# A change to a kernel

A Trainium2 kernel in raw Bass. Each change is traced through the code before it is run; then its result is given, and at the end why.

## The inputs

From the reference program:

~~~python
kernel_name = 'mk_decoder_postln_d2_seqx_r8_5334b3'
~~~

The reference program's inputs, by name, type and shape:

~~~text
x: float32 [16, 128, 256]
ctx_2048: float32 [16, 128, 256]
L0_attn_W: float32 [512, 256]
L0_attn_b: float32 [512]
L0_xattn_ssm_kernel: float32 [16, 256]
L0_xattn_D: float32 [16]
L0_ffn_select_weight: float32 [8, 256, 8]
L0_ffn_select_mean_diff: float32 [8, 256]
L0_ffn_imp_center: float32 [8]
L0_ffn_imp_slope: float32 [8]
L0_ffn_lora_update: float32 [8, 256, 8]
L0_ffn_lora_degen: float32 [8, 256, 8]
L0_ffn_bias_w: float32 [8, 256]
L0_ffn_debias_w: float32 [8, 256]
L1_attn_Wq: float32 [256, 256]
L1_attn_Wk: float32 [64, 256]
L1_attn_Wv: float32 [64, 256]
L1_attn_Wo: float32 [256, 256]
L1_xattn_ln_w: float32 [256]
L1_xattn_ln_b: float32 [256]
L1_xattn_wq: float32 [2048, 256]
L1_xattn_wq_scale: float32 []
L1_xattn_q_in_scale: float32 [256]
L1_xattn_wqx: float32 [2048, 256]
L1_xattn_wqx_scale: float32 []
L1_xattn_qx_in_scale: float32 [256]
L1_xattn_wk: float32 [1024, 256]
L1_xattn_wk_scale: float32 []
L1_xattn_k_in_scale: float32 [256]
L1_xattn_wv: float32 [1024, 256]
L1_xattn_wv_scale: float32 []
L1_xattn_v_in_scale: float32 [256]
L1_xattn_w_kv_x: float32 [2048, 256]
L1_xattn_qln_w: float32 [128]
L1_xattn_qln_b: float32 [128]
L1_xattn_kln_w: float32 [128]
L1_xattn_kln_b: float32 [128]
L1_xattn_qxln_w: float32 [128]
L1_xattn_qxln_b: float32 [128]
L1_xattn_kxln_w: float32 [128]
L1_xattn_kxln_b: float32 [128]
L1_xattn_wproj: float32 [256, 4096]
L1_xattn_proj_w_scale: float32 []
L1_xattn_proj_in_scale: float32 []
L1_xattn_proj_smooth: float32 [4096]
L1_ffn_w_gate: float32 [256, 8]
L1_ffn_w1: float32 [8, 256, 512]
L1_ffn_w3: float32 [8, 256, 512]
L1_ffn_w2: float32 [8, 512, 256]
~~~

## The kernel

This version passes the check below. Parts that the changes do not touch are left out, as marked.

~~~python
import numpy as np
import concourse.bass as bass
from concourse import mybir
from contextlib import ExitStack
F32, F32R, BF16 = mybir.dt.float32, mybir.dt.float32r, mybir.dt.bfloat16
I32, U16 = mybir.dt.int32, mybir.dt.uint16
ACT = mybir.ActivationFunctionType
ALU = mybir.AluOpType
AX = mybir.AxisListType
B, S, C = 16, 128, 256
P = 128
CB = C // P
TOK = B * S
W512 = 512
NTG = TOK // W512
# ... lines 16 to 22 left out
HQ, HKV, HD = 16, 4, 16
G, D = 8, 128
UW = 4 * D
PAIRS = G // 2
PIECES = 2 * CB
FP8_MAX = 448.0
FP8_MIN_NORMAL = 2.0 ** -6
ROUND = 1.5 * 2.0 ** 20
E, I = 8, 512
IB = I // P
SOFTCAP = 30.0
PIECE = 2
UP_PIECES = 2 * E // PIECE
# ... lines 36 to 41 stand in the diff
                  ("kxw", 1), ("kxb", 1), ("lnw", 2), ("lnb", 2), ("sq", 2), ("sk", 2), ("sv", 2),
                  ("sqx", 2), ("smooth", 32), ("wsq", 1), ("wsk", 1), ("wsv", 1), ("wsqx", 1),
                  ("pin", 1), ("pw", 1), ("dskip", CH), ("center", NE0), ("slope", NE0)):
    SMALL[_name] = (_at, _at + _n)
    _at += _n
NSMALL = _at
class Links:
    def __init__(self, eng, sem):
        self.eng, self.sem, self.base, self.n, self.i, self.per = eng, sem, 0, 0, None, 0
# ... lines 51 to 55 left out
    def __call__(self, ins):
        ins.then_inc(self.sem, 1)
        self.n += 1
        at = self.base + self.n
        self.eng.wait_ge(self.sem, at if self.i is None else self.i * self.per + at)
# ... lines 61 to 66 left out
def skewed(eng, outer, per, stages, peel=1):
    def step(b, g, i=None, j=0):
        for stage, lag in stages:
            at, back = (g - lag) % per, -((g - lag) // per)
# ... lines 71 to 88 left out
def build(nc, io, stop=99):
    ctx = ExitStack()
    with ctx:
        held = []
        def sem(name):
            held.append(nc.alloc_semaphore(name=name))
            return held[-1]
        def layer(f, *a, **k):
            f(*a, **k, **args)
# ... lines 98 to 105 stand in the diff
        row_stats = sbuf(ctx, "row_stats", [P, B, 6], F32)
        ps = [ctx.enter_context(nc.psum_tensor(f"ps{i}", [P, W512], F32)) for i in range(8)]
        def col(name, k=0):
            a = SMALL[name][0] + k
            return small[:, a:a + 1]
        def cols(name):
            return small[:, slice(*SMALL[name])]
        if stop > 4:
            io["rows_x"] = nc.dram_tensor("rows_x", (TOK + P, C), F32, kind="Internal").ap()
            io["sums"] = nc.dram_tensor("sums", (TOK + P, C), F32, kind="Internal").ap()
        if stop > 3:
# ... lines 117 to 124 stand in the diff
                routed = RoutedWeights(routed_ctx, sbuf, nc)
                layer(front_layer, routed)
                quant = Quant(routed_ctx, sbuf) if stop > 3 else None
                with ExitStack() as causal_ctx:
                    causal = CausalWeights(causal_ctx, sbuf, nc) if stop > 2 else None
                    if stop > 2:
                        layer(routed_layer, routed, causal)
                    if stop > 3:
                        layer(causal_layer, causal, row_stats, quant)
# ... lines 134 to 140 stand in the diff
            layer(gate_layer, experts)
            layer(moe_layer, experts)
            return
        out_done = sem("out_done")
# ... lines 145 to 149 left out
class RowNorm:
    def __init__(self, tag, shared, falling, pairs, ctx, sem, sbuf, X, XT, ps, ident):
        self.shared, self.falling, self.pairs, self.X, self.XT, self.ps, self.ident = shared, falling, pairs, X, XT, ps, ident
        self.row_stats = sbuf(ctx, tag + "_row_stats", [P, B, 6], F32)
# ... lines 154 to 173 left out
    def statistics(self, dve, b):
        if b % 2 == 0:
            dve.wait_ge(self.turned, b // 2 + 1)
        dve.bn_stats(self.row_stats[:, b, :], self.tile(b)).then_inc(self.rows, 1)
    def moments(self, dve, b):
        dve.wait_ge(self.rows, b + 1)
        dve.bn_aggr(self.mean_var[:, b, :], self.row_stats[:, b, :]).then_inc(self.means, 1)
# ... lines 181 to 186 left out
    def fallen_by_act(self, act, tg):
        g = self.group(tg)
        act.wait_ge(self.means, 4 * tg + 4)
        act.activation(self.fall[:, g], self.mean_var[:, g, 0], ACT.Copy, scale=-1.0).then_inc(self.falls, 1)
# ... lines 191 to 204 left out
    def normed_by_dve(self, dve, tg):
        for b in self.dve_rows(tg):
            dve.tensor_scalar(self.X[:, b, :], self.tile(b), self.mean_var[:, b, 0:1], self.rstd[:, b:b + 1],
                              ALU.subtract, ALU.mult).then_inc(self.by_dve, 1)
    def normed_by_act(self, act, tg):
        act.wait_ge(self.shifts, tg + 1)
        for b in self.act_rows(tg):
            act.activation(self.X[:, b, :], self.tile(b), ACT.Identity, bias=self.shift[:, b:b + 1],
                           scale=self.rstd[:, b:b + 1]).then_inc(self.by_act, 1)
# ... lines 214 to 231 left out
class Centring:
    def __init__(self, ctx, sem, sbuf):
        self.raw = sbuf(ctx, "raw_weights", [P, 2 * PAIRS, PIECES, UW], F32)
# ... lines 235 to 243 left out
    def folds(self, act, col, cols):
        for j, (si, sw) in enumerate((("sq", "wsq"), ("sk", "wsk"), ("sv", "wsv"), ("sqx", "wsqx"))):
            act.activation(self.fold[:, j, :], cols(si), ACT.Copy, scale=col(sw)).then_inc(self.folded, 1)
        act.wait_ge(self.folded, 4)
    def weight(self, act, io, w):
        heads = [(i, h) for i in range(PIECES) for h in range(4 if i < CB else 2)]
        cross, raw, total = w // PAIRS, self.raw, self.total
        act.wait_ge(self.loaded[w], 16)
        for i, h in heads:
            x = raw[:, w, i, h * D:(h + 1) * D]
            j = 1 if i >= CB else 3 if cross else 0
            scale = 1.0 if cross and i >= CB else self.fold[:, j, i % CB:i % CB + 1]
            act.activation(x, x, ACT.Copy, scale=scale, accum_out=total[:, w % 2, i, h:h + 1]).then_inc(self.summed, 1)
        for i in range(CB, PIECES):
            if not cross:
                x = raw[:, w, i, 2 * D:UW]
                act.activation(x, x, ACT.Copy, scale=self.fold[:, 2, i % CB:i % CB + 1]).then_inc(self.shifted, 1)
        act.wait_ge(self.summed, len(heads) * (w + 1))
        act.activation(total[:, w % 2, 0:CB, :], total[:, w % 2, 0:CB, :], ACT.Copy, scale=-1.0 / D).then_inc(self.means, 1)
# ... lines 263 to 269 left out
        act.dma_start(io["centred"][w, :, :, :], raw[:, w, :, :]).then_inc(self.stored, 16)
def front_layer(routed, nc, io, sem, sbuf, X, XT, small, ident, ps, col, cols):
    UNITS, RING, AHEAD = 2 * CH, 8, 3
    ctx = ExitStack()
    with ctx:
# ... lines 275 to 287 left out
        n0 = RowNorm("n0", (0, 1), (1, 2, 3), ((4, 5), (6, 7), (0, 1), (4, 5)), ctx, sem, sbuf, X, XT, ps, ident)
        n1 = RowNorm("n1", (2, 3), (0, 1), ((0, 1), (4, 5), (2, 3), (6, 7)), ctx, sem, sbuf, X, XT, ps, ident)
        centring = Centring(ctx, sem, sbuf)
        d_x, d_w, d_small, d_tz, d_ct = [sem(f"a_dx{k}") for k in range(NTG)], sem("a_dw"), sem("a_dsmall"), sem("a_dtz"), sem("a_dct")
# ... lines 292 to 303 left out
        with nc.Block() as block:
            @block.sync
            def _(sp):
                sp.dma_start(wa[:, :, :], io["wa"].rearrange("(k p) n -> p k n", p=P)).then_inc(d_w, 16)
                sp.dma_start(small[:, :], io["small"]).then_inc(d_small, 16)
# ... lines 309 to 317 left out
            def _(pe):
# ... lines 319 to 352 left out
                pe.wait_ge(s_act, 4 * (NTG - 1) + 2)
                summed(2)
                pe.wait_ge(s_act, 4 * NTG)
# ... lines 356 to 393 left out
            def _(act):
# ... lines 395 to 398 left out
                def evacuate(tg, ms):
                    if tg >= 2:
                        act.wait_ge(s_scan, 2 * (tg - 1))
                    for m in ms:
                        act.wait_ge(s_mm, 4 * tg + m + 1)
                        out = (gate if m < CB else val)[:, tg % 2, m % CB, :]
                        act.activation(out, ps[m][:, :], ACT.Sigmoid if m < CB else ACT.Tanh,
                                       bias=col("ab", m)).then_inc(s_act, 1)
# ... lines 407 to 670 left out
def routed_layer(weights, causal, nc, io, sem, sbuf, X, XT, small, ident, ps, col, cols):
    ctx = ExitStack()
    with ctx:
# ... lines 674 to 686 left out
        row_stats = sbuf(ctx, "c_row_stats", [P, B, 6], F32)
# ... lines 688 to 701 left out
        with nc.Block() as block:
# ... lines 703 to 771 left out
            def _(act):
# ... lines 773 to 780 left out
                def normed(g):
                    act.wait_ge(s_shift, g + 1)
                    for b in by_act(g):
                        act.activation(X[:, b, :], X[:, b, :], ACT.Identity, bias=shift[:, b:b + 1],
                                       scale=rstd[:, b:b + 1]).then_inc(s_by_act, 1)
# ... lines 786 to 800 left out
            def _(dve):
# ... lines 802 to 841 left out
                def residual(b):
# ... lines 843 to 908 left out
def causal_layer(held_weights, row_stats, quant, nc, io, sem, sbuf, X, XT, small, ident, ps, col, cols):
    ctx = ExitStack()
    with ctx:
# ... lines 912 to 915 left out
        side = sbuf(ctx, "side", [P, 2, HKV], F32)
# ... lines 917 to 925 left out
        weights = Weights("sw_", quant, 0, io, sem, sbuf, ctx)
        (s_side, s_mm, s_k, s_q, s_v, s_s, s_mx, s_ex, s_rc, s_pn, s_tp, s_cp, s_c, s_cc, s_o,
         s_x) = (sem("d_" + n) for n in ("side", "mm", "k", "q", "v", "s", "mx", "ex", "rc", "pn",
# ... lines 929 to 940 left out
        KEYS, VALUES = C, C + P
# ... lines 942 to 950 left out
        with nc.Block() as block:
# ... lines 952 to 956 left out
            def _(pool):
                def normalise(h):
# ... lines 959 to 1059 left out
            def _(act):
                act.wait_ge(own.zeroed, 3)
                def values(u):
# ... lines 1063 to 1066 left out
                    act.activation(v[:, u.b % 3, :, 0:P].rearrange("p r (h s) -> p r h s", h=HKV)[:, :, :, 0:HD],
                                   bP[:, VALUES:VALUES + HKV * HD].rearrange("p (h d) -> p h d", h=HKV).unsqueeze(1)
                                   .to_broadcast([P, 2, HKV, HD]), ACT.Copy).then_inc(s_v, 1)
                def exps(u):
# ... lines 1071 to 1084 left out
                def rows_scaled(u):
# ... lines 1086 to 1089 left out
                    act.activation(lnx[:, u.par, :], X[:, u.b, :], ACT.Copy, scale=second[:, u.b:u.b + 1]).then_inc(s_lnx, 1)
                batches([(values, 1), (rows_scaled, 5), (high, 1), (exps, 2)])
            @block.vector
            def _(dve):
# ... lines 1094 to 1096 left out
                dve.tensor_reduce(side1[:, :], side[:, :, :], AX.X, ALU.add).then_inc(s_side, 1)
# ... lines 1098 to 1138 left out
                def row_moments(u):
                    dve.wait_ge(s_row, u.b + 1)
                    dve.bn_aggr(mean_var[:, u.b, :], row_stats[:, u.b, :]).then_inc(s_mean, 1)
                def row_normed(u):
                    dve.wait_ge(s_first, u.b + 1)
                    dve.tensor_scalar(X[:, u.b, :], X[:, u.b, :], mean_var[:, u.b, 0:1], first[:, u.b:u.b + 1],
                                      ALU.subtract, ALU.mult).then_inc(s_normed, 1)
# ... lines 1146 to 1150 left out
                def residual(u):
                    dve.wait_ge(s_o, u.b + 1)
                    dve.tensor_tensor(X[:, u.b, :], X[:, u.b, :], bF[:, C:2 * C], ALU.add).then_inc(s_x, 1)
                def statistics(u):
                    dve.wait_ge(s_x, u.b + 1)
                    dve.bn_stats(row_stats[:, u.b, :], X[:, u.b, :]).then_inc(s_row, 1)
# ... lines 1157 to 1160 left out
class Weights:
    def __init__(self, tag, quant, first, io, sem, sbuf, ctx):
        self.quant, self.first, self.io = quant, first, io
# ... lines 1164 to 1169 left out
    def raw(self, w, i):
# ... lines 1171 to 1183 left out
    def high(self, act, w, i):
        act.wait_ge(self.d_w, 16 * (w - self.first) + 16)
        act.activation(self.quant.whi[:, w % 2, i // CB, i % CB, :], self.raw(w, i), ACT.Copy).then_inc(self.s_hi, 1)
    def low(self, pool, w, i):
        pool.wait_ge(self.s_hi, self.count(w, i))
        pool.tensor_tensor(self.quant.wlo[:, w % 2, i // CB, i % CB, :], self.raw(w, i),
                           self.quant.whi[:, w % 2, i // CB, i % CB, :].bitcast(F32), ALU.subtract).then_inc(self.s_lo, 1)
    def rows_high(self, act, w, i):
        act.wait_ge(self.d_p, 16 * (w - self.first) + 16)
        act.activation(self.quant.phi[:, w % 2, i, :, :], self.raw_rows(w, i), ACT.Copy).then_inc(self.s_phi, 1)
    def rows_low(self, pool, w, i):
        pool.wait_ge(self.s_phi, self.count(w, i, 2))
        pool.tensor_tensor(self.quant.plo[:, w % 2, i, :, :], self.raw_rows(w, i),
                           self.quant.phi[:, w % 2, i, :, :].bitcast(F32), ALU.subtract).then_inc(self.s_plo, 1)
class Quant:
    def __init__(self, ctx, sbuf):
        self.whi = sbuf(ctx, "whi", [P, 2, 2, CB, UW], F32R)
        self.wlo = sbuf(ctx, "wlo", [P, 2, 2, CB, UW], F32R)
        self.phi = sbuf(ctx, "phi", [P, 2, 2, 2, C], F32R)
        self.plo = sbuf(ctx, "plo", [P, 2, 2, 2, C], F32R)
        self.inv = sbuf(ctx, "inv", [P, 4, CB], F32)
# ... lines 1205 to 1207 left out
    def constants(self, dve, col, cols):
        for j, si in enumerate(("sq", "sk", "sv", "sqx")):
            dve.reciprocal(self.inv[:, j, :], cols(si))
        dve.reciprocal(self.invsm[:, :], cols("smooth"))
        dve.tensor_scalar(self.pscale[:, :], col("pin"), col("pw"), None, ALU.mult)
        for h, names in enumerate((("qw", "qb", "kw", "kb"), ("qxw", "qxb", "kxw", "kxb"))):
            for j, name in enumerate(names):
# ... lines 1215 to 1238 stand in the diff
        sem("e_" + n) for n in ("y", "clamp", "power", "magic", "signs", "z", "acted", "copied"))
    def code(n, q):
        return xq[:, n // CB, n % CB, q * W512:(q + 1) * W512]
    def bank(n, q):
        return ps[(n * TILES + q) % 8][:, :]
    with nc.Block() as block:
# ... lines 1245 to 1252 left out
        @block.tensor
        def _(pe):
            for _ in range(3):
                pe.matmul(ps[7][:, 0:2 * P], ident[:, :], ident[:, :].unsqueeze(1).to_broadcast([P, 2, P]), start=True, stop=True)
# ... lines 1257 to 1263 stand in the diff
                        pe.wait_ge(s_copied, (n - 2) * (TILES - BY_ACT) + q - BY_ACT + 1)
                    at = slice(q * W512, (q + 1) * W512)
                    pe.matmul(bank(n, q), plus[:, :], y[:, n % 3, at], start=True, stop=False)
                    pe.matmul(bank(n, q), plus[:, :], m[:, n % 2, at], start=False, stop=False)
                    pe.matmul(bank(n, q), minus[:, :], m[:, n % 2, at], start=False, stop=True).then_inc(s_z, 1)
        @block.scalar
        def _(act):
# ... lines 1271 to 1277 stand in the diff
            scaled(1)
            for n in range(N):
                if n + 2 < N:
                    scaled(n + 2)
                for q in range(BY_ACT):
                    act.wait_ge(s_z, n * TILES + q + 1)
                    act.activation(code(n, q), bank(n, q), ACT.Copy).then_inc(s_acted, 1)
            act.wait_ge(s_acted, N * BY_ACT)
        @block.vector
        def _(dve):
            def clamp(n, i):
                dve.wait_ge(s_y, n + 2 if n else i + 1)
                h = halves[i]
                dve.tensor_scalar(y[:, n % 3, h], y[:, n % 3, h], FP8_MAX, -FP8_MAX, ALU.min, ALU.max).then_inc(s_clamp, 1)
            def power(n, i):
                dve.wait_ge(s_clamp, 2 * n + i + 1)
                h = halves[i]
                dve.tensor_scalar(p2[:, n % 2, h].bitcast(U16), y[:, n % 3, h].bitcast(U16), 0x7F80, None,
                                  ALU.bitwise_and).then_inc(s_power, 1)
            def magic(n, i):
                if n >= 2:
                    dve.wait_ge(s_z, (n - 1) * TILES)
                dve.wait_ge(s_power, 2 * n + i + 1)
                h = halves[i]
                dve.tensor_scalar(m[:, n % 2, h], p2[:, n % 2, h], FP8_MIN_NORMAL, ROUND, ALU.max, ALU.mult
                                  ).then_inc(s_magic, 1)
# ... lines 1304 to 1313 left out
            def copied(n):
                for q in range(BY_ACT, TILES):
                    dve.wait_ge(s_z, n * TILES + q + 1)
                    dve.tensor_copy(code(n, q), bank(n, q)).then_inc(s_copied, 1)
            for n in range(N):
# ... lines 1319 to 1321 left out
            copied(N - 1)
            dve.wait_ge(s_copied, N * (TILES - BY_ACT))
class Pair:
    def __init__(self, n):
        self.n, self.w, self.b = n, n // B, n % B
        self.cross, self.p = divmod(self.w, PAIRS)
        self.slot, self.par, self.place = self.w % 2, n % 2, n % 4
        self.last = self.w == 2 * PAIRS - 1
def in_steps(stages):
    units = 2 * PAIRS * B
    for step in range(units + max(lag for _, lag in stages)):
# ... lines 1333 to 1339 stand in the diff
    UNITS = 2 * PAIRS * B
    SELF = PAIRS * B
    KEYS, VALUES, CROSS = 1, 2, 3
    CHI, CLO = 0, 1
    invsm, aff, pscale = quant.invsm, quant.aff, quant.pscale
    whi, wlo, phi, plo = quant.whi, quant.wlo, quant.phi, quant.plo
    with ctx:
        weights = Weights("aw_", quant, 1, io, sem, sbuf, ctx)
        raw = sbuf(ctx, "raw_context", [P, 4, CB, S], F32)
        w2_low = sbuf(ctx, "w2_rest", [P, 2 * I], F32R)
        w2_high = sbuf(ctx, "w2_top", [P, 2 * I], F32R)
        d_w2, s_w2_high, s_w2_low = (sem("u_w2_" + n) for n in ("loaded", "high", "low"))
        stat = sbuf(ctx, "stat", [P, 2, 18], F32)
        var = sbuf(ctx, "var", [P, 2, 6], F32)
# ... lines 1354 to 1360 stand in the diff
        qkt = sbuf(ctx, "qkt", [P, 2, HEADS + 2, S], F32)
        neg = sbuf(ctx, "neg_", [P, 2, HEADS], F32)
        pr = sbuf(ctx, "pr_", [P, 2, HEADS, S], F32)
        tot = sbuf(ctx, "tot", [P, 2, HEADS], F32)
        rec = sbuf(ctx, "rec_", [P, 2, HEADS], F32)
        y = sbuf(ctx, "y", [P, 2, HEADS * S], BF16)
        m = sbuf(ctx, "m", [P, 2, HEADS * S], BF16)
        t = sbuf(ctx, "t", [P, 2, HEADS * S], F32)
        z = sbuf(ctx, "z", [P, 2, HEADS * S], F32R)
        mean_var = sbuf(ctx, "row_mean_var", [P, B, 2], F32)
        spread = sbuf(ctx, "row_spread", [P, B], F32)
        scale, fall, shift = (sbuf(ctx, "row_" + n, [P, B], F32) for n in ("scale", "fall", "shift"))
# ... lines 1373 to 1385 stand in the diff
        def w2_half(u):
            return slice(0, I) if u.b == 3 else slice(I, 2 * I) if u.b == 13 else None
        def piece(u, first, every, count):
            i, off = divmod(u.b - first, every)
            return i if u.w + 1 < 2 * PAIRS and off == 0 and 0 <= i < count else None
        with nc.Block() as block:
            @block.sync
            def _(sp):
                def load_weights(u):
                    if piece(u, 1, 1, 1) is not None:
                        weights.load(sp, u.w + 1)
                        weights.load_rows(sp, u.w + 1)
                def load_w2(u):
                    if u.b != 0:
                        return
                    if u.w:
                        sp.wait_ge(w2_stored, 16 * 2 * u.w)
                    sp.dma_start(w2_low[:, :].bitcast(F32).rearrange("p (k n) -> p k n", k=IB),
                                 io["w2"][u.w, :, :].rearrange("(k p) n -> p k n", p=P)).then_inc(d_w2, 16)
                def store_w2(u):
# ... lines 1406 to 1408 left out
                    for name, part in (("w2_high", w2_high), ("w2_low", w2_low)):
                        sp.dma_start(io[name][u.w, :, :], part[:, :].bitcast(F32)).then_inc(w2_stored, 16)
                def load_context(u):
                    b = context(u, -2)
                    if b is None:
# ... lines 1414 to 1419 stand in the diff
                    if not u.last or u.b == B - 1:
                        return
                    sp.wait_ge(s_normed, u.b + 1)
                    for name in ("rows_x", "sums"):
                        sp.dma_start(io[name][u.b * S:(u.b + 1) * S, :], X[:, u.b, :]).then_inc(rows_stored, 16)
                in_steps([(load_w2, 0), (load_weights, 0), (load_context, 0), (store_w2, 0), (store_rows, 7)])
            @block.tensor
            def _(pe):
                pe.wait_ge(s_cst, 3)
                def queries(u):
                    if u.n >= 1:
# ... lines 1431 to 1436 stand in the diff
                        mm = pe.matmul(bQ[:, :], x[:, k, :], wlo[:, u.slot, 0, k, :], start=False, stop=(k == CB - 1))
                    mm.then_inc(s_q, 1)
                def keys_values(u):
                    if u.n >= 1:
# ... lines 1441 to 1451 left out
                    else:
                        for a, e, j in ((0, QW, KEYS), (QW, UW, VALUES)):
# ... lines 1454 to 1519 left out
                def keep_warm(u, count):
                    pe.wait_ge(s_qn, UNITS)
                    for _ in range(count):
                        pe.matmul(bQ[:, :], columns(CROSS, 0)[:, 0, :], whi[:, u.slot, 0, 0, :], start=True, stop=True)
                in_steps([(queries, 0), (keys_values, 0), (turn_p_warm, 3), (turn_q, 1), (turn_k, 1), (output, 5), (values, 3),
                          (scores, 1), (late_output, 5)])
                for _ in range(WARM_AT_END):
# ... lines 1527 to 1532 stand in the diff
                        return
                    act.wait_ge(d_c[b % 4], 16 * (b // 4) + 16)
                    act.wait_ge(s_kv, SELF - B + b + 1)
                    act.activation(columns(CHI, b), raw[:, b % 4, :, :], ACT.Copy).then_inc(s_chi, 1)
                def prepare(u):
                    i = piece(u, 5, 2, PIECES)
                    if i is not None:
# ... lines 1540 to 1543 left out
                    if i is not None:
# ... lines 1545 to 1548 left out
                    if part is not None:
                        act.wait_ge(d_w2, 16 * u.w + 16)
                        act.activation(w2_high[:, part], w2_low[:, part].bitcast(F32), ACT.Copy).then_inc(s_w2_high, 1)
                def turned_q(u):
# ... lines 1553 to 1556 left out
                    act.activation(qkt[:, u.par, 0:HEADS, :], bTQ[:, :].rearrange("p (h s) -> p h s", h=HEADS),
                                   ACT.Identity, bias=a[:, 1:2], scale=a[:, 0:1]).then_inc(s_qt, 1)
                def turned_k(u):
# ... lines 1560 to 1563 left out
                    act.activation(qkt[:, u.par, HEADS:HEADS + 2, :], bTK[:, 0:2 * S].rearrange("p (h s) -> p h s", h=2),
                                   ACT.Identity, bias=a[:, 3:4], scale=a[:, 2:3]).then_inc(s_kt, 1)
                def exps(u):
# ... lines 1567 to 1573 left out
                def turned_p(u):
# ... lines 1575 to 1577 left out
                    act.activation(pt[:, u.par, :], bR[:, :], ACT.Copy).then_inc(s_pt, 1)
                def scaled(u):
# ... lines 1580 to 1582 left out
                    for h in range(HEADS):
                        head = HEADS * u.w + h
                        ins = act.activation(y[:, u.par, h * S:(h + 1) * S], bO[:, h * S:(h + 1) * S], ACT.Copy,
                                             scale=invsm[:, head:head + 1])
                    ins.then_inc(s_y, 1)
                def row_normed(u):
                    if u.last and u.b < B - 1:
# ... lines 1590 to 1596 stand in the diff
            def _(pool):
                pool.memset(half[:, :], -0.5).then_inc(s_cst, 1)
# ... lines 1599 to 1604 stand in the diff
                        return
                    pool.wait_ge(s_chi, b + 1)
                    pool.tensor_tensor(columns(CLO, b), raw[:, b % 4, :, :], columns(CHI, b).bitcast(F32),
                                       ALU.subtract).then_inc(s_clo, 1)
                def prepare(u):
                    i = piece(u, 5, 2, PIECES)
                    if i is not None:
# ... lines 1612 to 1615 left out
                    if i is not None:
# ... lines 1617 to 1620 left out
                    if part is not None:
                        pool.wait_ge(s_w2_high, 2 * u.w + 1 + (part.start > 0))
                        pool.tensor_tensor(w2_low[:, part], w2_low[:, part].bitcast(F32), w2_high[:, part].bitcast(F32),
                                           ALU.subtract).then_inc(s_w2_low, 1)
                def deviation(u):
# ... lines 1626 to 1633 left out
                def normalise(u):
                    pool.wait_ge(s_rec, u.n + 1)
                    pool.tensor_tensor(pr[:, u.par, :, :], pr[:, u.par, :, :],
                                       rec[:, u.par, :].unsqueeze(2).to_broadcast([P, HEADS, S]), ALU.mult).then_inc(s_pn, 1)
                def rounded(u):
# ... lines 1639 to 1641 left out
                    pool.tensor_tensor(z[:, u.par, :], t[:, u.par, :], m[:, u.par, :], ALU.subtract).then_inc(s_z, 1)
                def row_deviation(u):
                    if not u.last:
                        return
                    b = slice(u.b, u.b + 1)
                    pool.wait_ge(s_mean, u.b + 1)
                    pool.tensor_scalar(spread[:, b], mean_var[:, u.b, 1:2], LN_EPS, None, ALU.add).then_inc(s_spread, 1)
                    pool.wait_ge(s_spread, u.b + 1)
                    pool.tensor_tensor(scale[:, b], spread[:, b], half[:, 0:1], ALU.pow).then_inc(s_scale, 1)
                    if u.b == B - 1:
                        return
                    pool.tensor_scalar(fall[:, b], mean_var[:, u.b, 0:1], -1.0, None, ALU.mult).then_inc(s_fall, 1)
# ... lines 1654 to 1663 stand in the diff
                        dve.wait_ge(s_var, u.n - 1)
                    for h in range(2):
                        two = bQ[:, h * QW:(h + 1) * QW].rearrange("p (h d) -> p d h", h=2)
                        dve.bn_stats(stat[:, u.par, 6 * h:6 * h + 6], two)
# ... lines 1668 to 1671 left out
                def apply_q(u):
# ... lines 1673 to 1689 left out
                def reciprocals(u):
# ... lines 1691 to 1694 left out
                def clamp(u):
                    dve.wait_ge(s_y, u.n + 1)
                    dve.tensor_scalar(y[:, u.par, :], y[:, u.par, :], FP8_MAX, -FP8_MAX, ALU.min, ALU.max).then_inc(s_yc, 1)
                def power(u):
# ... lines 1699 to 1701 left out
                    dve.tensor_scalar(m[:, u.par, :].bitcast(U16), y[:, u.par, :].bitcast(U16), 0x7F80, None,
                                      ALU.bitwise_and).then_inc(s_p2, 1)
                def magic(u):
                    dve.wait_ge(s_p2, u.n + 1)
                    dve.tensor_scalar(m[:, u.par, :], m[:, u.par, :], FP8_MIN_NORMAL, ROUND, ALU.max, ALU.mult).then_inc(s_m, 1)
                def rounding(u):
                    dve.wait_ge(s_m, u.n + 1)
                    dve.tensor_tensor(t[:, u.par, :], y[:, u.par, :], m[:, u.par, :], ALU.add).then_inc(s_t, 1)
                def residual(u):
# ... lines 1711 to 1713 left out
                    if u.last:
                        dve.wait_ge(s_x, u.n + 1)
                        dve.bn_stats(row_stats[:, u.b, :], X[:, u.b, :]).then_inc(s_row, 1)
                def row_moments(u):
                    if u.last:
# ... lines 1719 to 1725 stand in the diff
                                  ).then_inc(s_last_normed, 1)
                dve.wait_ge(s_last_normed, 1)
class Experts:
    def __init__(self, ctx, sbuf, nc, stored, w2_stored):
# ... lines 1730 to 1736 left out
        self.stored, self.w2_stored = stored, w2_stored
        self.STORES, self.W2_LOADS = 16 * 2 * B, 16 * 2
    def place(self, q):
        e, i = divmod(q, 2)
        return i, slice(e * PIECE, (e + 1) * PIECE)
# ... lines 1742 to 1746 left out
    def load_w2(self, sp, io):
        sp.wait_ge(self.w2_stored, 16 * 2 * E)
# ... lines 1749 to 1751 left out
    def split_high(self, act, q):
        i, e = self.place(q)
        act.wait_ge(self.up_loaded[q], 16)
        act.activation(self.high[:, i, e, :], self.low[:, i, e, :].bitcast(F32), ACT.Copy).then_inc(self.s_hi, 1)
    def split_low(self, dve, q):
        i, e = self.place(q)
        dve.wait_ge(self.s_hi, q + 1)
        dve.tensor_tensor(self.low[:, i, e, :], self.low[:, i, e, :].bitcast(F32),
                          self.high[:, i, e, :].bitcast(F32), ALU.subtract).then_inc(self.s_lo, 1)
def gate_layer(experts, nc, io, sem, sbuf, X, small, ident, ps, col, cols):
    ctx = ExitStack()
    with ctx:
        gate = experts.gate
        XT = sbuf(ctx, "g_turned_rows", [P, CB, TOK], F32)
# ... lines 1766 to 1768 left out
        s_pad, s_turned, s_left, s_right, s_dots, s_across, s_logits = (
            sem("g_" + n) for n in ("pad", "turned", "left", "right", "dots", "across", "logits"))
        with nc.Block() as block:
            @block.sync
            def _(sp):
                sp.dma_start(gate[:, :, 0:E], io["w_gate"].rearrange("(k p) n -> p k n", p=P)).then_inc(d_gate, 16)
                experts.load_up(sp, io, range(0, UP_PIECES // 2))
                for name in ("rows_x", "sums"):
                    sp.dma_start(io[name][(B - 1) * S:B * S, :], X[:, B - 1, :]).then_inc(experts.stored, 16)
# ... lines 1778 to 1801 left out
            def _(act):
                for tg in range(NTG):
                    act.wait_ge(s_turned, tg * 2 + 1)
                    act.activation(XT[:, 0, tg * W512:(tg + 1) * W512], ps[tg * 2][:, :], ACT.Copy).then_inc(s_left, 1)
                experts.split_high(act, 0)
            @block.vector
            def _(dve):
                for tg in range(NTG):
                    dve.wait_ge(s_turned, tg * 2 + 2)
                    dve.tensor_copy(XT[:, 1, tg * W512:(tg + 1) * W512], ps[tg * 2 + 1][:, :]).then_inc(s_right, 1)
# ... lines 1812 to 1816 left out
def moe_layer(experts, nc, io, sem, sbuf, X, small, ident, ps, col, cols):
    ctx = ExitStack()
# ... lines 1819 to 1823 left out
    with ctx:
# ... lines 1825 to 1865 left out
        spare = sbuf(scratch_ctx, "f_router", [P, 30 * P], F32)
# ... lines 1867 to 1893 left out
        PER = 3
        PEEL = NT // PER
        TURN_X, UP, DOWN, ADD = 2, 3, 4, 5
# ... lines 1897 to 1902 left out
        with nc.Block() as block:
# ... lines 1904 to 1931 left out
            def _(pe):
                def subtract(q):
                    pe.wait_ge(experts.s_hi, q + 1)
                    for at, (i, e, c) in chunks(q):
                        if at >= len(turns):
                            pe.wait_ge(s_left, at - len(turns) + 1)
# ... lines 1938 to 1973 left out
                def up(u):
# ... lines 1975 to 1980 left out
                    at = bass.ds(expert[(u.g + UP) % PER + 1], 1)
# ... lines 1982 to 2022 left out
            def _(act):
                act.activation(minus[:, :], ident[:, :], ACT.Copy, scale=-1.0).then_inc(s_minus, 1)
                logits = ps[6][:, :].rearrange("p (i j e) -> p j i e", i=4, e=ROWS)[:, :, :, 0:E]
                act.activation(lg[:, :, :].rearrange("p (j i) e -> p j i e", i=4), logits, ACT.Tanh,
                               scale=1.0 / SOFTCAP).then_inc(s_th, 1)
# ... lines 2028 to 2061 left out
                for q in range(QUARTERS // 2):
                    act.wait_ge(s_shift, q + 1)
                    for b in by_act(q):
                        act.activation(X[:, b, :], X[:, b, :], ACT.Identity, bias=shift[:, b:b + 1],
                                       scale=rstd[:, b:b + 1]).then_inc(s_by_act, 1)
# ... lines 2067 to 2117 left out
            def _(dve):
# ... lines 2119 to 2225 left out
                def scaled(q):
# ... lines 2227 to 2236 left out
def _launch_arrays(i):
    f = np.float32
    a = {k: np.asarray(v) for k, v in i.items()}
    io = {}
# ... lines 2241 to 2245 left out
    small = [blk(a["L0_attn_b"])] + [blk(a[n + k]) for k in ("qln_w", "qln_b", "kln_w", "kln_b", "qxln_w", "qxln_b",
# ... lines 2247 to 2251 left out
    ctx = a["ctx_2048"].reshape(TOK, C)
# ... lines 2253 to 2270 left out
    side = lambda w: w.reshape(w.shape[0], -1, C)
# ... lines 2272 to 2274 left out
        io[name] = np.stack([even, odd], axis=1).reshape(G, C, UW)
# ... lines 2276 to 2286 left out
    io = {k: nc.dram_tensor(k + "_dram", v.shape, mybir.dt.from_np(v.dtype), kind="ExternalInput").ap()
          for k, v in arrays.items()}
# ... lines 2289 to 2292 left out
~~~

## The check

Each version is built for the chip and then run in the instruction-level simulator with its race detector on. The run must end, and the outputs must be finite and agree with the reference within bounds. A version can fail by a data race, a semaphore race, a deadlock, NaN or inf, wrong values, a read of memory that it has not written, or a refusal by the build. The simulator fills memory that was never written with NaN and refuses most reads of bytes that still belong to an earlier tile.

## Change 1, to the kernel above

~~~diff
--- before.py
+++ after.py
@@ -36,6 +36,8 @@
 ROWS = 32
 WARM_UNITS, WARM_PRODUCTS, WARM_AT_END, BY_PE = 4, (3, 4), 15, (0, 2, 3, 7)
 WHOLE = 1.5 * 2.0 ** 23
+EARLY = 3 * W512
+LATE_SELF, LATE = 3 * CB, 3 * CB + CB * NTG
 SMALL = {}
 _at = 0
 for _name, _n in (("ab", 4), ("qw", 1), ("qb", 1), ("kw", 1), ("kb", 1), ("qxw", 1), ("qxb", 1),
@@ -98,8 +100,8 @@
             nc.clear_and_free_semaphores(list(held))
             held.clear()
             nc.all_engine_barrier()
-        def sbuf(c, name, shape, dt):
-            return c.enter_context(nc.sbuf_tensor(name, shape, dt))
+        def sbuf(c, name, shape, dt, side="left"):
+            return c.enter_context(nc.sbuf_tensor(name, shape, dt, side=side))
         X = sbuf(ctx, "X", [P, B, C], F32)
         small = sbuf(ctx, "small", [P, NSMALL], F32)
         ident = sbuf(ctx, "ident", [P, P], F32)
@@ -117,8 +119,8 @@
             for name in ("w2_high", "w2_low"):
                 io[name] = nc.dram_tensor(name, (E, P, 2 * I), F32, kind="Internal").ap()
         io["centred"] = nc.dram_tensor("centred", (2 * PAIRS, P, PIECES, UW), F32, kind="Internal").ap()
-        with ExitStack() as rows_ctx:
-            XT = sbuf(rows_ctx, "XT", [P, CB, TOK], F32)
+        with ExitStack() as rows_ctx, ExitStack() as columns_ctx:
+            XT = sbuf(columns_ctx, "XT", [P, CB, TOK], F32, side="right")
             args = dict(nc=nc, io=io, sem=sem, sbuf=sbuf, X=X, XT=XT, small=small, ident=ident, ps=ps,
                         col=col, cols=cols)
             with ExitStack() as routed_ctx:
@@ -134,7 +136,7 @@
                 if stop > 4:
                     rows_stored = nc.alloc_semaphore(name="rows_stored")
                     w2_stored = nc.alloc_semaphore(name="w2_stored")
-                    layer(quant_layer, row_stats, quant, rows_stored, w2_stored)
+                    layer(quant_layer, columns_ctx, rows_ctx, row_stats, quant, rows_stored, w2_stored)
         args.pop("XT")
         if stop > 5:
             experts = Experts(ctx, sbuf, nc, rows_stored, w2_stored)
@@ -1215,24 +1217,24 @@
                 k = (float(D) ** -0.5 if j < 2 else 1.0) * (1.0 if j % 2 else float(D) ** 0.5)
                 ins = dve.tensor_scalar(self.aff[:, h, j:j + 1], col(name), k, None, ALU.mult)
         return ins
-def quant_layer(row_stats, quant, rows_stored, w2_stored, nc, io, sem, sbuf, **args):
+def quant_layer(columns_ctx, rows_ctx, row_stats, quant, rows_stored, w2_stored, nc, io, sem, sbuf, **args):
     args = dict(nc=nc, io=io, sem=sem, sbuf=sbuf, **args)
-    XT, cols, col = args["XT"], args["cols"], args["col"]
     ctx = ExitStack()
     with ctx:
-        xq = sbuf(ctx, "xq", [P, 4, CB, TOK], F32R)
+        xq = sbuf(ctx, "xq", [P, 3, CB, TOK], F32R)
         with ExitStack() as inner:
             round_codes(inner, xq, quant, **args)
-        attention(xq, row_stats, quant, rows_stored, w2_stored, **args)
+        columns_ctx.close()
+        xcross = sbuf(rows_ctx, "xcross", [P, CB, TOK], F32R, side="right")
+        attention(xq, xcross, row_stats, quant, rows_stored, w2_stored, **args)
 def round_codes(ctx, xq, quant, nc, io, sem, sbuf, X, XT, small, ident, ps, col, cols):
-    N = 4 * CB
-    TILES = TOK // W512
-    BY_ACT = TILES // 2
-    HALF = TOK // 2
-    halves = [slice(h * HALF, (h + 1) * HALF) for h in range(2)]
-    y = sbuf(ctx, "y0", [P, 3, TOK], BF16)
-    p2 = sbuf(ctx, "p20", [P, 2, TOK], BF16)
-    m = sbuf(ctx, "m0", [P, 2, TOK], BF16)
+    N = 3 * CB
+    TILES = EARLY // W512
+    BY_ACT = TILES // 2 + 1
+    halves = [slice(0, W512), slice(W512, EARLY)]
+    y = sbuf(ctx, "y0", [P, 3, EARLY], BF16)
+    p2 = sbuf(ctx, "p20", [P, 2, EARLY], BF16)
+    m = sbuf(ctx, "m0", [P, 2, EARLY], BF16)
     plus = sbuf(ctx, "plus", [P, P], BF16)
     minus = sbuf(ctx, "minus", [P, P], BF16)
     s_y, s_clamp, s_power, s_magic, s_signs, s_z, s_acted, s_copied = (
@@ -1257,7 +1259,7 @@
             pe.wait_ge(s_signs, 4)
             for n in range(N):
                 for q in range(TILES):
-                    pe.wait_ge(s_magic, 2 * n + q // 2 + 1)
+                    pe.wait_ge(s_magic, 2 * n + min(q, 1) + 1)
                     if n >= 2 and q < BY_ACT:
                         pe.wait_ge(s_acted, (n - 2) * BY_ACT + q + 1)
                     elif n >= 2:
@@ -1271,7 +1273,7 @@
             def scaled(n):
                 if n >= 3:
                     act.wait_ge(s_z, (n - 2) * TILES)
-                for h in (halves if n == 0 else [slice(0, TOK)]):
+                for h in (halves if n == 0 else [slice(0, EARLY)]):
                     act.activation(y[:, n % 3, h], XT[:, n % CB, h], ACT.Copy,
                                    scale=quant.inv[:, n // CB, n % CB:n % CB + 1]).then_inc(s_y, 1)
             scaled(0)
@@ -1333,7 +1335,7 @@
         for stage, lag in stages:
             if 0 <= step - lag < units:
                 stage(Pair(step - lag))
-def attention(xq, row_stats, quant, rows_stored, w2_stored, nc, io, sem, sbuf, X, XT, small, ident, ps, col, cols):
+def attention(xq, xcross, row_stats, quant, rows_stored, w2_stored, nc, io, sem, sbuf, X, XT, small, ident, ps, col, cols):
     ctx = ExitStack()
     QW = 2 * D
     HEADS = 4
@@ -1354,7 +1356,7 @@
         half = sbuf(ctx, "half", [P, 6], F32)
         deps = sbuf(ctx, "deps", [P, 6], F32)
         rstd = sbuf(ctx, "rstd", [P, 2, 8], F32)
-        spare = XT[:, :, :].rearrange("p k n -> p (k n)")
+        spare = sbuf(ctx, "spare", [P, 8 * UW], F32)
         qn = spare[:, 0:2 * UW].rearrange("p (i h d) -> p i h d", i=2, h=HEADS)
         kvn = spare[:, 2 * UW:6 * UW].rearrange("p (i h d) -> p i h d", i=4, h=HEADS)
         pt = spare[:, 6 * UW:8 * UW].rearrange("p (i n) -> p i n", i=2)
@@ -1373,13 +1375,26 @@
         s_fall, s_shift, s_last_normed = sem("u_fall"), sem("u_shift"), sem("u_last_normed")
         s_row, s_mean, s_spread, s_scale, s_normed = (sem("u_" + n) for n in ("row", "mean", "spread", "scale", "normed"))
         d_c = [sem(f"u_dc{k}") for k in range(4)]
+        s_late_y, s_late_clamp, s_late_p2, s_late_m, s_late_t, s_late_z = (
+            sem("u_late_" + n) for n in ("y", "clamp", "p2", "m", "t", "z"))
         names = ("cst", "chi", "clo", "q", "kv", "stat", "var", "rstd", "qn", "kvn", "tq", "tk", "qt", "kt", "sc", "neg",
                  "ex", "rec", "pn", "tp", "pt", "o", "y", "yc", "p2", "m", "t", "z", "w", "x")
         (s_cst, s_chi, s_clo, s_q, s_kv, s_stat, s_var, s_rstd, s_qn, s_kvn, s_tq, s_tk, s_qt, s_kt, s_sc, s_neg,
          s_ex, s_rec, s_pn, s_tp, s_pt, s_o, s_y, s_yc, s_p2, s_m, s_t, s_z, s_w, s_x) = (sem(f"u_{n}") for n in names)
         bQ, bKV, bTQ, bTK, bS, bR, bO, bW = ps
         def columns(j, b):
-            return xq[:, j, :, b * S:(b + 1) * S]
+            return (xcross[:, :, :] if j == CROSS else xq[:, j, :, :])[:, :, b * S:(b + 1) * S]
+        late_raw = raw[:, :, :, :].rearrange("p i k s -> p (i k s)")
+        late_y, late_m = (late_raw[:, i * C:(i + 1) * C].bitcast(BF16) for i in range(2))
+        late_t = late_raw[:, W512:2 * W512]
+        def late(u, after):
+            i, off = divmod(u.n - after, 2) if u.n - after < 2 * LATE_SELF else divmod(u.n - after + 2 * LATE_SELF, 4)
+            return i if off == 0 and 0 <= i < LATE else None
+        def late_place(i):
+            if i < LATE_SELF:
+                return i // CB, i % CB, slice(EARLY, TOK)
+            q, k = divmod(i - LATE_SELF, CB)
+            return CROSS, k, slice(q * W512, (q + 1) * W512)
         def context(u, after):
             b = u.n - (SELF - B) - after
             return b if 0 <= b < B else None
@@ -1414,6 +1429,8 @@
                         return
                     if b >= 4:
                         sp.wait_ge(s_clo, b - 3)
+                    else:
+                        sp.wait_ge(s_late_z, LATE)
                     sp.dma_start(raw[:, b % 4, :, :], io["ctxT"].rearrange("(k p) n -> p k n", p=P)[
                         :, :, b * S:(b + 1) * S]).then_inc(d_c[b % 4], 16)
                 def store_rows(u):
@@ -1431,6 +1448,10 @@
                         pe.wait_ge(s_qn, u.n)
                     if u.w and u.b == 0:
                         pe.wait_ge(weights.s_lo, weights.count(u.w, CB - 1))
+                    if u.n == EARLY // S:
+                        pe.wait_ge(s_late_z, LATE_SELF)
+                    if u.n == SELF:
+                        pe.wait_ge(s_late_z, LATE)
                     x = columns(CROSS if u.cross else 0, u.b)
                     for k in range(CB):
                         pe.matmul(bQ[:, :], x[:, k, :], whi[:, u.slot, 0, k, :], start=(k == 0), stop=False)
@@ -1527,6 +1548,15 @@
                     pe.matmul(bQ[:, :], columns(CROSS, 0)[:, 0, :], whi[:, 1, 0, 0, :], start=True, stop=True)
             @block.scalar
             def _(act):
+                def late_scaled(u):
+                    i = late(u, 0)
+                    if i is None:
+                        return
+                    if i:
+                        act.wait_ge(s_late_z, i)
+                    j, k, at = late_place(i)
+                    act.activation(late_y, XT[:, k, at], ACT.Copy, scale=quant.inv[:, j, k:k + 1]
+                                   ).then_inc(s_late_y, 1)
                 def context_high(u):
                     b = context(u, 3)
                     if b is None:
@@ -1590,7 +1620,7 @@
                         act.wait_ge(s_shift, u.b + 1)
                         act.activation(X[:, u.b, :], X[:, u.b, :], ACT.Identity, bias=shift[:, u.b:u.b + 1],
                                        scale=scale[:, u.b:u.b + 1]).then_inc(s_normed, 1)
-                in_steps([(turned_q, 2), (turned_k, 2), (prepare, 0), (context_high, 0), (scaled, 4), (row_normed, 8), (exps, 2),
+                in_steps([(late_scaled, 0), (turned_q, 2), (turned_k, 2), (prepare, 0), (context_high, 0), (scaled, 4), (row_normed, 8), (exps, 2),
                           (turned_p, 3)])
                 act.wait_ge(s_normed, B - 1)
             @block.gpsimd
@@ -1599,6 +1629,14 @@
                 pool.memset(rstd[:, :, :], 1.0).then_inc(s_cst, 1)
                 pool.memset(deps[:, :], D * LN_EPS).then_inc(s_cst, 1)
                 pool.wait_ge(s_cst, 3)
+                def late_rounded(u):
+                    i = late(u, 1)
+                    if i is None:
+                        return
+                    j, k, at = late_place(i)
+                    pool.wait_ge(s_late_t, i + 1)
+                    pool.tensor_tensor(xcross[:, k, at] if j == CROSS else xq[:, j, k, at], late_t, late_m, ALU.subtract
+                                       ).then_inc(s_late_z, 1)
                 def context_low(u):
                     b = context(u, 4)
                     if b is None:
@@ -1654,10 +1692,35 @@
                     pool.wait_ge(s_scale, u.b + 1)
                     pool.wait_ge(s_fall, u.b + 1)
                     pool.tensor_tensor(shift[:, b], fall[:, b], scale[:, b], ALU.mult).then_inc(s_shift, 1)
-                in_steps([(rounded, 5), (row_deviation, 7), (deviation, 0), (prepare, 0), (context_low, 0), (normalise, 2)])
+                in_steps([(rounded, 5), (row_deviation, 7), (late_rounded, 0), (deviation, 0), (prepare, 0), (context_low, 0), (normalise, 2)])
             @block.vector
             def _(dve):
                 dve.wait_ge(s_cst, 3)
+                def late_clamp(u):
+                    i = late(u, 0)
+                    if i is None:
+                        return
+                    dve.wait_ge(s_late_y, i + 1)
+                    dve.tensor_scalar(late_y, late_y, FP8_MAX, -FP8_MAX, ALU.min, ALU.max).then_inc(s_late_clamp, 1)
+                def late_power(u):
+                    i = late(u, 0)
+                    if i is None:
+                        return
+                    dve.wait_ge(s_late_clamp, i + 1)
+                    dve.tensor_scalar(late_m.bitcast(U16), late_y.bitcast(U16), 0x7F80, None, ALU.bitwise_and
+                                      ).then_inc(s_late_p2, 1)
+                def late_magic(u):
+                    i = late(u, 0)
+                    if i is None:
+                        return
+                    dve.wait_ge(s_late_p2, i + 1)
+                    dve.tensor_scalar(late_m, late_m, FP8_MIN_NORMAL, ROUND, ALU.max, ALU.mult).then_inc(s_late_m, 1)
+                def late_rounding(u):
+                    i = late(u, 0)
+                    if i is None:
+                        return
+                    dve.wait_ge(s_late_m, i + 1)
+                    dve.tensor_tensor(late_t, late_y, late_m, ALU.add).then_inc(s_late_t, 1)
                 def query_statistics(u):
                     dve.wait_ge(s_q, u.n + 1)
                     if u.n >= 2:
@@ -1719,7 +1782,8 @@
                         dve.wait_ge(s_row, u.b + 1)
                         dve.bn_aggr(mean_var[:, u.b, :], row_stats[:, u.b, :]).then_inc(s_mean, 1)
                 in_steps([(row_moments, 6), (apply_kv, 1), (maxima, 2), (query_statistics, 0), (clamp, 4), (key_statistics, 0), (power, 4),
-                          (magic, 4), (reciprocals, 2), (rounding, 4), (residual, 5), (apply_q, 0)])
+                          (late_clamp, 0), (magic, 4), (late_power, 0), (reciprocals, 2), (late_magic, 0), (rounding, 4),
+                          (residual, 5), (late_rounding, 0), (apply_q, 0)])
                 last = slice(B - 1, B)
                 dve.wait_ge(s_scale, B)
                 dve.tensor_scalar(X[:, B - 1, :], X[:, B - 1, :], mean_var[:, B - 1, 0:1], scale[:, last], ALU.subtract, ALU.mult
~~~

### Trace

**Step 1. The hunks in order.**
- Constants: `EARLY` = 1536, `LATE_SELF` = 6, `LATE` = 6 + 2*4 = 14.
- `sbuf` gains `side`. `XT` goes to the right side, owned by `columns_ctx`.
- `quant_layer`: `xq` has 3 slots. `columns_ctx.close()` follows `round_codes`, then `xcross` is allocated right.
- `round_codes`: N = 6, TILES = 3, BY_ACT = 2, halves of 512 and 1024 columns, and a new `s_magic` count.
- `attention`: `spare` becomes its own tensor. Six semaphores, late scratch in `raw`, `late` and `late_place` are new, and `columns` now takes `xcross` for CROSS.
- sync: `s_late_z` wait before contexts 0 to 3. tensor: waits at units 12 and 64.
- scalar, gpsimd, vector: the late stages, placed in `in_steps`.

**Step 2. PSUM banks in `round_codes`.** `bank(n, q)` is `ps[(n * TILES + q) % 8]`, so with three tiles a bank repeats after 8 tiles, no longer at the same q. For t = 3n+q the earlier user is t-8.
- q=0: it was (n-3,1), evacuated by ACT. PE waits `s_acted` for (n-2)*2+1, which is later in ACT's count.
- q=1: it was (n-3,2), evacuated by DVE, while the wait here names `s_acted`. Is DVE's copy ordered? At (n-1,2) PE already waited `s_copied` for (n-3)*1 + 0 + 1 = n-2, which counts tile (n-3,2). At n=3 that is unit (2,2) waiting for 1.
- q=2: it was (n-2,0), covered by the `s_acted` wait at (n,0).

The last trip with q=1, n=5, is t=16 on bank 0, previously t=8 = (2,2). PE waited `s_copied` >= 3 at (4,2). All three cases are ordered.

**Step 3. The other `round_codes` counts.** `2 * n + min(q, 1) + 1` asks half 0 for tile 0 and half 1 for tiles 1 and 2, which matches the new halves. `scaled(n)` waits `(n - 2) * TILES`: at n=3 that is 3, all of n=0, which frees y[0]. `magic` at n=2 waits 3, which frees m[0]. Final waits are 12 for ACT and 6 for DVE, equal to the increments. The order of DVE's calls is partly left out.

**Step 4. Space.** Attention previously held XT 16 KiB and xq 64 KiB per partition. Now it holds xq 48, xcross 16 and spare 16: the same 80 KiB. `round_codes` shrinks. `spare` has 4096 columns, as the rearranged XT had, so its views still fit. Does anything read `spare` before writing it? The printed views (`qn`, `kvn`, `pt`) are results; `pt` is written by `turned_p`. The writers of `qn` and `kvn` are left out, and nothing printed reads them first.

**Step 5. Freed XT.** `late_scaled` reads `XT[:, k, at]` after `columns_ctx.close()`, and `xcross`, of equal size and side, takes those bytes. Does a write to xcross destroy XT columns still needed? Late items 0 to 5 write only xq and read XT columns 1536:2048. Item 6 writes xcross k=0, 0:512, after reading exactly those XT columns; item 7 is k=1, 0:512; item 13 is k=1, 1536:2048. Each place is read once in this phase and overwritten only by its own item, so no later item loses input. The order is ACT read, `s_late_y`, clamp, power, magic, rounding, `s_late_t`, pool write. XT's bytes hold earlier written rows, so the read is of defined data.

**Step 6. The schedule from `late`.** With x = u.n - after: x=0,2,...,10 give 0..5; x=12 gives 24/4 = 6; x=16 gives 7; x=40 gives 13; x=44 gives 14, rejected. x=-1 gives off=1, None. ACT and DVE take item i at even unit e; pool takes it at e+1.

**Step 7. Scratch.** `late_raw` is 4*2*128 = 1024 fp32. `late_y` is 0:256 as 512 bf16, `late_m` is 256:512 likewise, and `late_t` is 512:1024: disjoint and each 512 elements wide. ACT's item i waits `s_late_z` >= i, so item i-1 is wholly done before y, m or t is overwritten. DVE's four operations each wait for the previous one's semaphore, one of the cures that the Trainium skill's Vector page gives for a same-engine read after write. The first context load is at b=0, n=46; contexts 0 to 3 wait for 14, reached by pool's unit 41, so DMA into `raw` comes after the last scratch use. All operands are in SBUF, so pool never meets PSUM.

**Step 8. Consumers.** Units 0 to 11 read xq columns below 1536. At n=12 `queries` waits for 6; `keys_values` follows on PE in the same step, so slots 1 and 2 are covered too. At n=64 the wait is 14 before xcross is read. `keep_warm` waits `s_qn` >= 128, so its `columns(CROSS, 0)` is late enough. `context_high` overwrites slot 0 only after `s_kv` >= 49, which PE reaches after the wait for 6.

**Step 9. Can these waits close a cycle?** For an item at even e, DVE's `late_rounding` stands after `residual` of unit e-5, which needs PE's outputs in step e, possibly `late_output`, behind `scores` of e-1. That needs ACT's `turned_q` and `turned_k` in step e+1. Does ACT's step e+1 start with a late wait? No: e+1 is odd, so `late_scaled` returns. ACT's step e before it needs `maxima` of e-2, which DVE issues early in step e. So `scores` proceeds, `residual` finishes, `late_rounding` runs, pool's e+1 proceeds, and ACT's e+2 is released. Pool in step e+1 first runs `rounded` of e-4, whose t came from DVE's step e. PE's wait at 12 needs pool step 11 and DVE step 10, neither of which needs PE step 12. Wait bodies in left-out lines are taken only by their stage lags.

**Step 10. Values.** `late_place` pairs j with `quant.inv[:, j, k]`: self 0,1,2 and CROSS=3, the indices of sq, sk, sv, sqx. Clamp, mask 0x7F80, max and multiply by ROUND, then (y+m)-m, repeat the early operations; t is fp32 and m a bf16 exact power-of-two multiple of 1.5. PE's plus/minus sum is replaced by DVE's add and pool's subtract, the same arithmetic as `rounding` and `rounded`. The result type F32R agrees with the matmuls' operands.

**Step 11. Build points.** `side="right"`, closing `columns_ctx` early, and `.bitcast(BF16)` from a four-byte view rest on the builder; the Trainium skill does not say. The close order is consistent: XT is the only right-side tensor printed when it is freed, and xcross is released with `rows_ctx` before `Experts`.

**Step 12. Weighing.** No printed line yields a fault. The riskiest new access is the read of freed XT under xcross; `pool.wait_ge(s_late_t, i + 1)` together with `act.wait_ge(s_late_z, i)` closes it. Remaining doubt lies with the resized bitcast, the right-side allocation and left-out stage bodies. The forecast is a pass.

Verdict before the run: it passes the check (chance of passing: 80 in 100).

### Result

The version passed the check.

## Why change 1 passed

A near version read memory that it had not written, or went out of bounds:

~~~text
RuntimeError: Attempt to read data for sbuf tensor xcross (id: 106) accessed memory that's potentially conflicting with
  - XT (line 104, 
~~~

From that version to this one:

~~~diff
--- before.py
+++ after.py
@@ -1227,5 +1227,4 @@
         columns_ctx.close()
         xcross = sbuf(rows_ctx, "xcross", [P, CB, TOK], F32R, side="right")
-        args.pop("XT")
         attention(xq, xcross, row_stats, quant, rows_stored, w2_stored, **args)
 def round_codes(ctx, xq, quant, nc, io, sem, sbuf, X, XT, small, ident, ps, col, cols):
@@ -1337,5 +1336,5 @@
             if 0 <= step - lag < units:
                 stage(Pair(step - lag))
-def attention(xq, xcross, row_stats, quant, rows_stored, w2_stored, nc, io, sem, sbuf, X, small, ident, ps, col, cols):
+def attention(xq, xcross, row_stats, quant, rows_stored, w2_stored, nc, io, sem, sbuf, X, XT, small, ident, ps, col, cols):
     ctx = ExitStack()
     QW = 2 * D
@@ -1557,5 +1556,5 @@
                         act.wait_ge(s_late_z, i)
                     j, k, at = late_place(i)
-                    act.activation(late_y, xcross[:, k, at].bitcast(F32), ACT.Copy, scale=quant.inv[:, j, k:k + 1]
+                    act.activation(late_y, XT[:, k, at], ACT.Copy, scale=quant.inv[:, j, k:k + 1]
                                    ).then_inc(s_late_y, 1)
                 def context_high(u):
~~~

The fault lies in how XT's bytes are read after `columns_ctx.close()`. `xcross` has the same shape size and side, and the message's conflict with XT shows the bytes overlap. The final version reads `XT[:, k, at]`, the name under which those bytes were written; pool then writes the same place as `xcross[:, k, at]`. Item 6 reads and replaces k=0, columns 0:512; item 13 does so for k=1, columns 1536:2048. No item reads a place that an earlier item has replaced. Items 0 to 5 read columns 1536:2048 and write only `xq`. `s_late_y`, the waits between DVE's four operations and `pool.wait_ge(s_late_t, i + 1)` chain read to write.

The near version had these waits too. It popped XT from `args`, dropped the parameter and read `xcross[:, k, at].bitcast(F32)`. The message refuses exactly a read of `xcross` that conflicts with XT: nothing had been written under the new name. The rule is the check's, stated with it and confirmed by the message: most reads of bytes that still belong to an earlier tile, this one among them, are refused. Whether the near version would give right values on a chip was not run; the address overlap suggests the same bytes.

The trace in hindsight. The forecast was right. Step 5 decided it: it followed XT through `xcross` item by item and noted that "XT's bytes hold earlier written rows". Recounted, one clause of step 5 does not hold: "Each place is read once in this phase" is untrue of columns 1536:2048, which items 0, 2 and 4 and then 12 read for k=0, and items 1, 3 and 5 and then 13 for k=1. Its conclusion stands, because all of these reads come before the place is overwritten. Step 12 names the right access but closes it with the two semaphore waits alone; the near version's printed change leaves both in place, so the name in the read is what separated the two runs. Steps 4 and 9 rested in part on left-out writers and stage bodies, and step 11 on the builder. The pass settles the right-side allocation, the early close, the resized bitcast and the absence of a deadlock in this build and simulation.

To carry over. When a freed tensor's bytes are reused in place, check both that each old value is read before its own overwrite and that the read goes through the tensor under which the bytes were written.
